# A change to a kernel

A Trainium2 kernel in raw Bass. Each change is traced through the code before it is run; then its result is given, and at the end why.

## The inputs

From the reference program:

~~~python
kernel_name = 'mk_flamingo_gated_d1_seqx_r8_7cd998'
~~~

The reference program's inputs, by name, type and shape:

~~~text
x: float32 [32, 56, 128]
ctx_1024: float32 [32, 1500, 128]
g_xattn: float32 [1]
g_ffn: float32 [1]
L0_xattn_qkv_w: float32 [384, 128]
L0_xattn_qkv_b: float32 [384]
L0_xattn_sa_out_w: float32 [128, 128]
L0_xattn_sa_out_b: float32 [128]
L0_xattn_in_proj_w: float32 [384, 128]
L0_xattn_in_proj_b: float32 [384]
L0_xattn_mha_out_w: float32 [128, 128]
L0_xattn_mha_out_b: float32 [128]
L0_xattn_lin1_w: float32 [512, 128]
L0_xattn_lin1_b: float32 [512]
L0_xattn_lin2_w: float32 [128, 512]
L0_xattn_lin2_b: float32 [128]
L0_xattn_ln1_g: float32 [128]
L0_xattn_ln1_b: float32 [128]
L0_xattn_ln2_g: float32 [128]
L0_xattn_ln2_b: float32 [128]
L0_xattn_ln3_g: float32 [128]
L0_xattn_ln3_b: float32 [128]
L0_ffn_router_w: float32 [4, 128, 4]
L0_ffn_router_b: float32 [4, 4]
L0_ffn_ln_g: float32 [4, 4, 128]
L0_ffn_ln_b: float32 [4, 4, 128]
L0_ffn_w1: float32 [4, 4, 128, 512]
L0_ffn_b1: float32 [4, 4, 512]
L0_ffn_w2: float32 [4, 4, 512, 128]
L0_ffn_b2: float32 [4, 4, 128]
~~~

## The kernel

This version passes the check below. Parts that the changes do not touch are left out, as marked.

~~~python
import concourse.bass as bass
from concourse import mybir
from contextlib import ExitStack
B, NQ, NKEY, C = 32, 56, 1500, 128
HEADS, HD = 8, 16
FF = 512
LAYERS, EXPERTS = 4, 4
TOK = B * NQ
P = 128
TP = PAIR = 2 * NQ
TILES = TOK // TP
KT, KP = 12, 125
QW = HEADS * NQ
STRIPS, SR = 4, 32
GROUPS, GT = 3, 4
KW = NKEY // GROUPS
CB = 8
CW = CB * NQ
CHUNKS = TOK // CW
CT = CW // TP
FT = FF // P
MS = 64.0
SQUARES = 9
COLUMNS = 10 + FT + LAYERS * EXPERTS
ROWS = 3 * P + LAYERS * EXPERTS + 2
EPS = 1e-5
WS = 64.0
def flamingo_block(nc, x, ctx_t, squares, columns, rows, dense, moe_columns, w1, w2, b2, out):
    f32, f16 = mybir.dt.float32, mybir.dt.float16
    ALU, ACT, AX = mybir.AluOpType, mybir.ActivationFunctionType, mybir.AxisListType
    add, sub, mul = ALU.add, ALU.subtract, ALU.mult
    es = ExitStack()
    with es:
        def sb(name, shape, dt=f32):
            return es.enter_context(nc.sbuf_tensor(name, shape, dt))
        def sem(name):
            return es.enter_context(nc.semaphore(name))
# ... lines 38 to 74 left out
        def early(words, dt=f32):
            v = q_region[:, at[0]:at[0] + words]
            at[0] += words
            return v if dt is f32 else v.bitcast(dt)
        k32 = [early(NKEY + 4) for i in range(2)]
        k16 = [early((NKEY + 4) // 2, f16) for i in range(2)]
        v_own = [early(KT * 2 * P).rearrange("p (t h w) -> p t h w", t=KT, h=HEADS) for i in range(2)]
        probs = [early(GT * QW).rearrange("p (s n) -> p s n", s=STRIPS) for i in range(2)]
        t32 = [sb(f"t32_{i}", [P, NKEY]) for i in range(2)]
        t_hi = [sb(f"t_hi{i}", [P, NKEY], f16) for i in range(2)]
        t_gate = sb("t_gate", [P, 1])
        t_lo = [sb(f"t_lo{i}", [P, NKEY], f16) for i in range(2)]
        qo = sb("qo", [P, B, PAIR])
        q16 = [sb(f"q16_{i}", [P, PAIR], f16) for i in range(2)]
        q32 = [sb(f"q32_{i}", [P, PAIR]) for i in range(2)]
        part_max = sb("part_max", [P, STRIPS, GROUPS])
        neg_max = sb("neg_max", [P, STRIPS])
        neg16 = sb("neg16", [P, STRIPS], f16)
        ident16 = sb("ident16", [P, P], f16)
        shift16 = [sb(f"shift16_{i}", [P, PAIR], f16) for i in range(2)]
        o_raw = sb("o_raw", [P, PAIR])
        sums = sb("sums", [P, PAIR])
        inverse = sb("inverse", [P, PAIR])
        w1_raw = sb("w1_raw", [P, EXPERTS, FF])
        w2_raw = sb("w2_raw", [P, EXPERTS * FT, P])
        def region(chunk, words, dt=f32, at=0):
            v = q_region[:, chunk * CB * QW + at:chunk * CB * QW + at + words]
            return v if dt is f32 else v.bitcast(dt)
        EW, HW = EXPERTS * FF // 2, FT * CW
# ... lines 104 to 128 left out
        psum = es.enter_context(nc.psum_tensor("psum", [P, 8, 512], f32))
        bank = [psum[:, i, :] for i in range(8)]
# ... lines 131 to 141 left out
        k_mm, k_done, k16_done, v_mm, v_done = (sem(n) for n in ("k_mm", "k_done", "k16_done", "v_mm", "v_done"))
        max_mm, max_read, neg_found, neg_ready, shift_mm, shift_ready = (
            sem(n) for n in ("max_mm", "max_read", "neg_found", "neg_ready", "shift_mm", "shift_ready"))
# ... lines 145 to 160 left out
        LN_IN, LN_ONE, LN_TWO, LN_THREE, LN_OUTER = range(5)
        LN_SLOT = (0, 1, 0, 1, 2)
        BR = 32
        def chunk(c):
            return slice(CT * c, CT * (c + 1)) if is_int(c) else bass.ds(c * CT, CT)
        def tiles_of(bank_i):
            return bank[bank_i][0:TP, :].rearrange("p (t c) -> p t c", t=CT)
        def units_before(l, g, e):
            return g * EXPERTS + (CHUNKS * EXPERTS * l + e)
# ... lines 170 to 177 left out
        def chained(engine, s, base):
            done = [0]
            def link(ins):
                done[0] += 1
                ins.then_inc(s, 1)
                engine.wait_ge(s, base + done[0])
            return link
        def router_terms(m):
            slot = m % 4
            return e_stds[0:TP, slot, :], lg_biases[0:TP, slot, :, :]
        def routed(m):
            return lg_two[:, m % 2], best_two[:, m % 2], second_two[:, m % 2]
        def follower(l, g):
            if is_int(g, 0):
                return CHUNKS * l + CHUNKS - 1, l, CHUNKS - 1
            if l == LAYERS - 1:
                return None
            return g + (CHUNKS * (l + 1) - 1), l + 1, g - 1
        def late(l, g):
            if l == 0 and g < 2:
                return None
            if is_int(g, 0):
                return follower(l - 1, CHUNKS - 1)
            return follower(l, g - 1)
        def settled(l, g):
            m = CHUNKS * l + g + 1
            return None if m == CHUNKS * LAYERS else (m, m % CHUNKS)
        block = es.enter_context(nc.Block())
        def seq_pairs(engine, step):
            step(0, 0)
            step(1, 1)
# ... lines 209 to 212 left out
            step(B - 1, 1)
        def asked(b):
            c, part = divmod(b - (CB + 1), CB)
            return (c, part) if 0 <= c < CHUNKS - 1 else (None, None)
        ASK_BANK, LAST_BANK = 4, 7
        def dense_bank(c, q):
            return q % 2 if c else (5, 6, 7, 0)[q]
        def dense_back(c):
            return 4 + c % 2
        def is_int(b, v=None):
            return type(b) is int and (v is None or b == v)
        def one(v, b):
            return v[:, b, :] if is_int(b) else v[:, bass.ds(b, 1), :].rearrange("p o w -> p (o w)")
        K_BANKS, V_BANKS, SHIFT_BANK = (7, 7, 6), (7, 7, 7), 5
        M_BANKS = (5, 6) * 6
        MAXES = STRIPS * GROUPS
        PAIRS = MAXES // 2
        @block.sync
        def _(sp):
            x_v = x.rearrange("(t p) c -> p t c", p=TP)
            for c in range(CHUNKS):
                sp.dma_start(x_tm[0:TP, chunk(c), :], x_v[:, chunk(c), :]).then_inc(x_loaded[c], 16)
            for b in range(2):
                sp.dma_start(t32[b][:], ctx_t[b]).then_inc(t_loaded[b], 16)
            sp.dma_start(dense_s[:], dense).then_inc(w_loaded, 16)
            sp.dma_start(moe_columns_s[:], moe_columns).then_inc(moe_loaded, 16)
            sp.dma_start(w1_raw[:], w1[0]).then_inc(w1_loaded, 16)
            sp.dma_start(w2_raw[:], w2[0]).then_inc(w2_loaded, 16)
            for l in range(LAYERS):
                sp.wait_ge(b2_cleared, l + 1)
                for row in (0, BR):
                    sp.dma_start(b2_raw[l][row:row + 1, :], b2[l:l + 1, :]).then_inc(b2_loaded, 16)
            def load_t(b, par):
                sp.wait_ge(t_split, b - 1)
                sp.dma_start(t32[par][:], ctx_t[b] if is_int(b) else ctx_t[bass.ds(b, 1), :, :].rearrange("o p n -> (o p) n")).then_inc(t_loaded[par], 16)
            with sp.Fori(1, B // 2) as i:
                for par in range(2):
                    load_t(i * 2 + par, par)
            for l in range(1, LAYERS):
                sp.wait_ge(w_split, 2 * EXPERTS * l - EXPERTS)
                sp.dma_start(w1_raw[:], w1[l]).then_inc(w1_loaded, 16)
                sp.wait_ge(w_split, 2 * EXPERTS * l)
                sp.dma_start(w2_raw[:], w2[l]).then_inc(w2_loaded, 16)
            out_v = out.rearrange("(t p) c -> p t c", p=TP)
            for g in range(CHUNKS):
                sp.wait_ge(out_ready, g + 1)
                sp.dma_start(out_v[:, chunk(g), :], x_tm[0:TP, chunk(g), :]).then_inc(out_stored, 16)
            sp.wait_ge(out_stored, 16 * CHUNKS)
        @block.gpsimd
        def _(pool):
            steps = [0]
            def step(ins):
                steps[0] += 1
                ins.then_inc(pool_step, 1)
                pool.wait_ge(pool_step, steps[0])
# ... lines 268 to 270 left out
            nc.gpsimd.memset(ones32[:], 1.0).then_inc(consts_made, 1)
            nc.gpsimd.memset(scale_h[:], MS / SR).then_inc(consts_made, 1)
            nc.gpsimd.memset(ones_w[:], 1.0).then_inc(consts_made, 1)
            nc.gpsimd.tensor_copy(ident16[:, :], ident[:, :]).then_inc(consts_made, 1)
            for i in range(2):
                nc.gpsimd.memset(v_own[i][0:KP, :, :, HD:SR], 1.0).then_inc(consts_made, 1)
            for l in range(LAYERS):
                nc.gpsimd.memset(b2_raw[l][:, :], 0.0).then_inc(b2_cleared, 1)
# ... lines 279 to 283 left out
            T = nc.gpsimd.tensor_tensor
            def scale(k, c):
                at = LN_SLOT[k], slice(CT * c, CT * (c + 1))
                pool.wait_ge(var_ready[k], c + 1)
                step(T(ln_scale[0:TP, *at], ln_var[0:TP, *at], neghalf[0:TP, :], ALU.pow))
                T(ln_shift[0:TP, *at], ln_neg[0:TP, *at], ln_scale[0:TP, *at], mul).then_inc(scale_ready[k], 1)
            def t_high(b, par):
                pool.wait_ge(t_loaded[par], 16 * (b // 2 + 1) if is_int(b) else (b - par) * 8 + 16)
                if not (is_int(b) and b < 2):
                    pool.wait_ge(v_mm, (b - 1) * GROUPS)
                T(t_gate[:, :], ones32[:, 0:1], ones32[:, 0:1], mul)
                nc.gpsimd.tensor_scalar(t_hi[par][:, :], t32[par][:, :], ones32[:, 0:1], 1.0, mul, mul).then_inc(t_cast, 1)
            def t_low(b, par):
                pool.wait_ge(t_cast, b + 1)
                T(t_lo[par][:, :], t32[par][:, :], t_hi[par][:, :], sub).then_inc(t_split, 1)
            def key_half(b, par, r):
                pool.wait_ge(k_done, b * GROUPS + (r + 1))
                keys = slice(r * KW, (r + 1) * KW)
                T(k16[par][:, keys], k32[par][:, keys], ones32[:, 0:1].to_broadcast([P, KW]), mul).then_inc(k16_done, 1)
            def query_half(b, par):
                pool.wait_ge(q_done, b // CB + 1 if is_int(b) else CHUNKS)
                nc.gpsimd.tensor_copy(q16[par][:, :], one(qo, b)[:, 0:PAIR]).then_inc(q16_done, 1)
            def query_copy(b, par):
                nc.gpsimd.tensor_copy(q32[par][:, :], one(qo, b)[:, 0:PAIR]).then_inc(q32_done, 1)
            scale(LN_IN, 0)
            scale(LN_IN, 1)
# ... lines 310 to 328 left out
            def residual_bias(c):
                if c == 0:
                    pool.wait_ge(rows_gated, 1)
                    pool.wait_ge(normed[LN_IN], CHUNKS)
                T(x_tm[0:TP, chunk(c), :], x_tm[0:TP, chunk(c), :], b3_row[0:TP, None, :].to_broadcast([TP, CT, P]), add).then_inc(x_biased, 1)
            def divide(b):
                pool.wait_ge(inv_ready, b + 1)
                T(qo[:, b, 0:PAIR], o_raw[:, 0:PAIR], inverse[:, :], mul).then_inc(ctx_done, 1)
            def split_piece(l, k):
                s, e = l % 2, k % EXPERTS
# ... lines 339 to 357 left out
            def sequence(b, par):
                if b < B - 2:
                    t_high(b + 2, par)
                    t_low(b + 2, par)
                    c, part = asked(b)
                    if part == 1:
                        scale(LN_TWO, c)
                    key_half(b + 2, par, 0)
                    query_half(b + 2, par)
                    key_half(b + 2, par, 1)
                    if b:
                        divide(b - 1)
                    key_half(b + 2, par, 2)
                    query_copy(b + 2, par)
                    if b < 2:
                        residual_bias(b)
                else:
                    if b == B - 2:
                        split_ready(0)
                    at = EXPERTS * (b - (B - 2))
                    for k in range(at, at + EXPERTS - 1):
                        split_piece(0, k)
                    divide(b - 1)
                    split_piece(0, at + EXPERTS - 1)
                    residual_bias(b - (B - 2) + 2)
# ... lines 383 to 385 left out
            TS = nc.gpsimd.tensor_scalar
            E_LINKS = 6
# ... lines 388 to 411 left out
            GATE_LINKS = 5
# ... lines 413 to 422 left out
            def weigh_experts(m, g):
# ... lines 424 to 428 left out
                link(T(best[a], best[a], picked[a], add))
                TS(comb_s[a, g, :, :], best[a], 0.5 / WS, None, mul).then_inc(comb_ready, 1)
            pool.wait_ge(w_loaded, 16)
            def first_routing(m):
                normalise_e(m, 0, lambda i: y_tm[0:TP, CT * m + i, :])
# ... lines 434 to 449 left out
            first_routing(3)
            def pieces(l, k0, k1):
                for k in range(k0, k1):
                    split_piece(l + 1, k)
# ... lines 454 to 483 left out
        def _(act):
            for dst, src in fold_loads:
                act.dma_start(dst, src).then_inc(fold_loaded, 16)
            def normalise(k, c, src, dst):
                act.wait_ge(scale_ready[k], c + 1)
                for i in range(CT):
                    t = CT * c + i
                    last = nc.scalar.activation(dst[0:TP, t, :], src(t, i), ACT.Identity, bias=ln_shift[0:TP, LN_SLOT[k], t:t + 1],
                                                scale=ln_scale[0:TP, LN_SLOT[k], t:t + 1])
                last.then_inc(normed[k], 1)
            def gained(c, bank_i, gain, s):
                a = {} if gain is None else {"scale": gain[:, 0:1], "bias": gain[:, 1:2]}
                nc.scalar.activation(f_t[:, c * CW:(c + 1) * CW], bank[bank_i][:, 0:CW], ACT.Identity, **a).then_inc(s, 1)
            def key_copy(b, par, r0=0, r1=GROUPS):
                for r in range(r0, r1):
                    act.wait_ge(k_mm, b * GROUPS + (r + 1))
                    nc.scalar.activation(k32[par][:, r * KW:(r + 1) * KW], bank[K_BANKS[r]][:, 0:KW], ACT.Copy, scale=1.0 / WS).then_inc(k_done, 1)
            def value_copy(b, par, g0=0, g1=GROUPS):
                for g in range(g0, g1):
                    act.wait_ge(v_mm, b * GROUPS + (g + 1))
                    nc.scalar.activation(v_own[par][0:KP, GT * g:GT * (g + 1), :, 0:HD],
                                         bank[V_BANKS[g]][0:KP, :].rearrange("p (t h w) -> p t h w", t=GT, h=HEADS), ACT.Copy, scale=1.0 / WS).then_inc(v_done, 1)
            def input_norm(c):
                normalise(LN_IN, c, lambda t, i: x_tm[0:TP, t, :], y_tm)
            def turned(c):
                act.wait_ge(y_tr, c + 1)
                gained(c, 0, None, y_tr_evac)
            def query_columns(c):
                act.wait_ge(q_mm, c + 1)
                for half in range(2):
                    last = nc.scalar.activation(qo[:, c * CB:(c + 1) * CB, half * NQ:(half + 1) * NQ],
                                                bank[3 + half][:, 0:CW].rearrange("p (b n) -> p b n", b=CB),
                                                ACT.Identity, bias=bq_s[half], scale=HD ** -0.5)
                last.then_inc(q_done, 1)
            def first_norm(c):
                normalise(LN_ONE, c, lambda t, i: z_tm[0:TP, t, :], z_tm)
# ... lines 520 to 522 left out
            turned(1)
            act.wait_ge(fold_loaded, 16 * len(fold_loads))
            nc.scalar.activation(gates, gates, ACT.Tanh).then_inc(gates_done, 1)
            key_copy(0, 0, 0, 1)
# ... lines 527 to 548 left out
            def probabilities(b, g, ring):
                act.wait_ge(score_mm, b * GROUPS + (g + 1))
                if not (is_int(b, 0) and g < 2):
                    act.wait_ge(pv_mm, b * GROUPS + (g - 1))
                nc.scalar.activation(probs[ring][0:KP, :, :], psum[0:KP, 0:STRIPS, 0:QW], ACT.Exp).then_inc(prob_done, 1)
            def copy_sums(b):
                act.wait_ge(pv_mm, b * GROUPS + GROUPS)
                if not is_int(b, 0):
                    act.wait_ge(ctx_done, b)
                nc.scalar.copy(o_raw[:, :], bank[4][:, 0:PAIR]).then_inc(o_copied, 1)
            def tokens_copy(c, bank_i):
                act.wait_ge(ca_back, c + 1)
                nc.scalar.copy(z_tm[0:TP, chunk(c), :], tiles_of(bank_i)).then_inc(ca_copied, 1)
            def second_norm(c):
                normalise(LN_TWO, c, lambda t, i: z_tm[0:TP, t, :], z_tm)
            def second_gained(c, bank_i):
                act.wait_ge(x2_tr, c + 1)
                gained(c, bank_i, ln2_s, x2_tr_evac)
            def dense_hidden(c, q):
                k = c * FT + q
                act.wait_ge(ff1_mm, k + 1)
                nc.scalar.activation(ffh[c][:, q, :], bank[dense_bank(c, q)][:, 0:CW], ACT.Relu, bias=l1b_s[:, q:q + 1]).then_inc(ff1_act, 1)
            def sequence(b, par):
                c, part = asked(b)
                probabilities(b, 0, par)
                if b:
                    copy_sums(b - 1)
                if part == 1:
                    tokens_copy(c, ASK_BANK)
                if part == 3:
                    second_gained(c, ASK_BANK)
                if b < B - 1:
                    value_copy(b + 1, 1 - par, 0, 1)
                probabilities(b, 1, 1 - par)
                if b == B - 1:
                    dense_hidden(0, 0)
                else:
                    value_copy(b + 1, 1 - par, 1, 2)
                    if part == 2:
                        second_norm(c)
                    value_copy(b + 1, 1 - par, 2, 3)
                if b < B - 2:
                    key_copy(b + 2, par, 0, 1)
                probabilities(b, 2, par)
                if b < B - 2:
                    key_copy(b + 2, par, 1, GROUPS)
            for b in range(B):
                sequence(b, b % 2)
            dense_hidden(0, 1)
            dense_hidden(0, 2)
            copy_sums(B - 1)
            nc.scalar.activation(gap[0:TP], gap[0:TP], ACT.Gelu)
            def split_xt(m, g):
                act.wait_ge(xt_mm, m + 1)
                nc.scalar.copy(xt_hi[:, bass.ds(g * CW, CW)], bank[6][:, 0:CW]).then_inc(xthi_done, 1)
            def gate(m):
                act.wait_ge(gap_ready, m + 1)
                nc.scalar.activation(gap[0:TP], gap[0:TP], ACT.Tanh, scale=0.5).then_inc(gate_tanh, 1)
            def bank_tiles(i_bank):
                return lambda t, i: bank[i_bank][0:TP, i * P:(i + 1) * P]
            def third_norm(c):
                normalise(LN_THREE, c, bank_tiles(dense_back(c)), z_tm)
            def outer_norm(c):
                normalise(LN_OUTER, c, lambda t, i: x_tm[0:TP, t, :], y_tm)
# ... lines 613 to 639 left out
                def half(q):
                    act.wait_ge(gelu_done, u * FT + (q + 1))
                    nc.scalar.copy(h_hi[par][:, q, :], h32[par][:, q, :]).then_inc(hhi_done, 1)
# ... lines 643 to 685 left out
        def _(dve):
            steps = [0]
            def step(ins):
                steps[0] += 1
                ins.then_inc(vec_step, 1)
                dve.wait_ge(vec_step, steps[0])
            V = nc.vector
            def variances(k, c, src):
                for i in range(CT):
                    last = V.bn_stats(stats[0:TP, i, :], src(CT * c + i, i))
                step(last)
                for i in range(CT):
                    last = V.bn_aggr(mv[0:TP, i, :], stats[0:TP, i, :])
                step(last)
                at = LN_SLOT[k], slice(CT * c, CT * (c + 1))
                V.tensor_scalar(ln_neg[0:TP, *at], mv[0:TP, :, 0], -1.0, None, mul)
                V.tensor_scalar(ln_var[0:TP, *at], mv[0:TP, :, 1], EPS, None, add).then_inc(var_ready[k], 1)
            def input_statistics(c):
                dve.wait_ge(x_loaded[c], 16)
                variances(LN_IN, c, lambda t, i: x_tm[0:TP, t, :])
            input_statistics(0)
            input_statistics(1)
            input_statistics(2)
            dve.wait_ge(fold_loaded, 16 * len(fold_loads))
            kv = squares_s[:, 5:7, :]
            step(V.tensor_scalar(kv, kv, WS, None, mul))
            step(V.tensor_copy(kv_hi[:], kv))
            V.tensor_tensor(kv_lo[:], kv, kv_hi[:], sub).then_inc(kv_split, 1)
            dve.wait_ge(folds_mm, 1)
# ... lines 715 to 718 left out
            V.tensor_copy(rw_sum[:].rearrange("p l e -> p (l e)"), bank[3][:, 260:276])
            step(V.tensor_scalar(rw_s, rw_s, WS, None, mul))
            step(V.tensor_copy(rw_hi[:], rw_s))
            V.tensor_tensor(rw_lo[:], rw_s, rw_hi[:], sub).then_inc(folds_done, 1)
            dve.wait_ge(folds_done, 2)
            input_statistics(3)
            def maximum(b, j):
                dve.wait_ge(max_mm, b * MAXES + (2 * j + 2))
                r, st = divmod(2 * j, STRIPS)
                V.tensor_reduce(out=part_max[0:PAIR, st:st + 2, r], in_=psum[0:PAIR, 5:7, 0:KW], axis=AX.X, op=ALU.max).then_inc(max_read, 1)
            def shift(b, par):
                dve.wait_ge(max_read, b * PAIRS + PAIRS)
                V.tensor_reduce(out=neg_max[0:PAIR, :], in_=part_max[0:PAIR, :, :], axis=AX.X, op=ALU.max, negate=True).then_inc(neg_found, 1)
                dve.wait_ge(neg_found, b + 1)
                V.tensor_scalar(neg16[0:PAIR, :], neg_max[0:PAIR, :], 1.0 / MS, None, mul).then_inc(neg_ready, 1)
                dve.wait_ge(shift_mm, b + 1)
                V.tensor_copy(shift16[par][:, :], bank[SHIFT_BANK][:, 0:PAIR]).then_inc(shift_ready, 1)
            def copy_b1(l, bank_i):
                dve.wait_ge(b1_mm, l + 1)
                V.tensor_copy(b1_rows[:, :], bank[bank_i][:, :]).then_inc(b1_copied, 1)
            def fold_b1(l, bank_i, at=256):
                dve.wait_ge(b1_turned, l + 1)
                turned = bank[bank_i][:, at:at + EXPERTS * FT].rearrange("p (q e) -> p e q", q=FT)
                V.tensor_tensor(b1_fold[l % 2][:].rearrange("p (e q) -> p e q", e=EXPERTS), turned,
                                b1_s[:, l, :].rearrange("p (e q) -> p e q", e=EXPERTS), add).then_inc(b1_done, 1)
            def attended(c):
                z = z_tm[0:TP, chunk(c), :]
                dve.wait_ge(normed[LN_IN], c + 1)
                if c < 2:
                    step(V.tensor_tensor(z, y_tm[0:TP, chunk(c), :], sa_bias[0:TP, None, :].to_broadcast([TP, CT, P]), add))
                dve.wait_ge(sa_mm, c + 1)
                V.tensor_tensor(z, tiles_of(1), z if c < 2 else y_tm[0:TP, chunk(c), :], add).then_inc(sa_added, 1)
            def first_statistics(c):
                dve.wait_ge(sa_added, c + 1)
                variances(LN_ONE, c, lambda t, i: z_tm[0:TP, t, :])
            def first_gained(c):
                dve.wait_ge(z_tr, c + 1)
                V.tensor_scalar(f_t[:, c * CW:(c + 1) * CW], bank[2][:, 0:CW], ln1_s[:, 0:1], ln1_s[:, 1:2], mul, add).then_inc(z_tr_evac, 1)
# ... lines 757 to 782 left out
            own_sums = [HD + i % HD for i in range(SR)]
            def gather_sums(b):
                dve.wait_ge(o_copied, b + 1)
                V.stream_shuffle(sums[:, :], o_raw[:, :], own_sums).then_inc(sums_ready, 1)
            def invert_sums(b):
                dve.wait_ge(sums_ready, b + 1)
                if b:
                    dve.wait_ge(ctx_done, b)
                V.reciprocal(inverse[:, :], sums[:, :]).then_inc(inv_ready, 1)
            def to_residual(c, bank_i, bias, s):
                V.scalar_tensor_tensor(out=f_t[:, c * CW:(c + 1) * CW], in0=bank[bank_i][:, 0:CW], scalar=bias[:, 0:1],
                                       in1=f_t[:, c * CW:(c + 1) * CW], op0=add, op1=add).then_inc(s, 1)
            def asked_residual(c, bank_i):
                dve.wait_ge(ca_mm, c + 1)
                to_residual(c, bank_i, ca_bias, ca_added)
            def tile_statistics(c):
                dve.wait_ge(ca_copied, c + 1)
                for i in range(CT):
                    last = V.bn_stats(stats[0:TP, i, :], z_tm[0:TP, CT * c + i, :])
                step(last)
            def token_variances(k, c):
                for i in range(CT):
                    last = V.bn_aggr(mv[0:TP, i, :], stats[0:TP, i, :])
                step(last)
                at = LN_SLOT[k], slice(CT * c, CT * (c + 1))
                V.tensor_scalar(ln_neg[0:TP, *at], mv[0:TP, :, 0], -1.0, None, mul)
                V.tensor_scalar(ln_var[0:TP, *at], mv[0:TP, :, 1], EPS, None, add).then_inc(var_ready[k], 1)
            def sequence(b, par):
                more = b < B - 1
                c, part = asked(b)
                for j in range(PAIRS):
                    if more:
                        maximum(b + 1, j)
                    if j == 1:
                        if part == 0:
                            asked_residual(c, ASK_BANK)
                        if part == 1:
                            tile_statistics(c)
                    if b and j == 2:
                        gather_sums(b - 1)
                    if part == 1 and j == 3:
                        token_variances(LN_TWO, c)
                    if b and j == 4:
                        invert_sums(b - 1)
                if more:
                    shift(b + 1, 1 - par)
            def output_bias(l):
                if l == 0:
                    dve.wait_ge(b2_loaded, 16 * 2 * LAYERS)
                rows = slice(0, P)
                step(V.tensor_scalar(b2_raw[l][rows, :], b2_raw[l][rows, :], WS, None, mul))
                step(V.tensor_copy(b2_parts[l][rows, :], b2_raw[l][rows, :]))
                V.tensor_tensor(b2_parts[l][BR:BR + 1, :], b2_raw[l][BR:BR + 1, :], b2_parts[l][BR:BR + 1, :], sub).then_inc(b2_ready, 1)
# ... lines 836 to 841 left out
            def bank_tiles(i_bank):
                return lambda t, i: bank[i_bank][0:TP, i * P:(i + 1) * P]
            def outer_residual(c):
                dve.wait_ge(normed[LN_THREE], c + 1)
                z, xc = z_tm[0:TP, chunk(c), :], x_tm[0:TP, chunk(c), :]
                step(V.tensor_tensor(z, z, g3_row[0:TP, None, :].to_broadcast([TP, CT, P]), mul))
                dve.wait_ge(x_biased, c + 1)
                step(V.tensor_tensor(xc, xc, z, add))
                variances(LN_OUTER, c, lambda t, i: x_tm[0:TP, t, :])
            def e_statistics(m, src):
                if not is_int(m, 0):
                    dve.wait_ge(e_normed, m)
                for i in range(CT):
                    last = V.bn_stats(e_stats_s[0:TP, i, :], src(i))
                last.then_inc(e_stats, 1)
            def split_xt(m, g):
                dve.wait_ge(xthi_done, m + 1)
                V.tensor_tensor(xt_lo[:, bass.ds(g * CW, CW)], bank[6][:, 0:CW], xt_hi[:, bass.ds(g * CW, CW)], sub).then_inc(xtlo_done, 1)
            RANK_LINKS = 5
# ... lines 861 to 884 left out
            def dense_residual(c):
                dve.wait_ge(ff2_mm, c + 1)
                to_residual(c, 2 + c % 2, l2b_s, ff2_added)
            def third_variances(c):
                dve.wait_ge(ff_back, c + 1)
                variances(LN_THREE, c, bank_tiles(dense_back(c)))
            def routing_statistics(c):
                dve.wait_ge(normed[LN_OUTER], c + 1)
                e_statistics(c, lambda i: y_tm[0:TP, CT * c + i, :])
# ... lines 894 to 912 left out
            def low_parts(l, g, e):
                u, par = units_before(l, g, e), e % 2
                for q in range(FT):
                    dve.wait_ge(hhi_done, u * FT + (q + 1))
                    V.tensor_tensor(h_lo[par][:, q, :], h32[par][:, q, :], h_hi[par][:, q, :], sub).then_inc(hlo_done, 1)
# ... lines 918 to 936 left out
            def finish(g):
                V.scalar_tensor_tensor(out=x_tm[0:TP, chunk(g), :], in0=y_grp[0:TP],
                                       scalar=gates[0:TP, 1:2], in1=x_tm[0:TP, chunk(g), :], op0=mul, op1=add).then_inc(out_ready, 1)
# ... lines 940 to 1002 left out
        def _(pe):
            def mm(dst, lhs, rhs, start=True, stop=True):
                return nc.tensor.matmul(dst, lhs, rhs, start=start, stop=stop)
            pe.wait_ge(fold_loaded, 16 * len(fold_loads))
            pe.wait_ge(consts_made, 6)
            mm(bank[3][:, 0:128], sa_wv_s, sa_wot_s)
# ... lines 1009 to 1012 left out
            def to_features(c, src, bank_i, s):
                for i in range(CT):
                    last = nc.tensor.transpose(bank[bank_i][:, i * TP:(i + 1) * TP], src[0:TP, CT * c + i, :], ident[0:TP, 0:TP])
                last.then_inc(s, 1)
            def to_tokens(c, bank_i, s):
                for i in range(CT):
                    t = CT * c + i
                    last = nc.tensor.transpose(bank[bank_i][0:TP, i * P:(i + 1) * P], f_t[:, t * TP:(t + 1) * TP], ident[:])
                last.then_inc(s, 1)
            def queries(c):
                if c == 0:
                    pe.wait_ge(folds_done, 2)
                else:
                    pe.wait_ge(q_done, c)
                for half in range(2):
                    last = mm(bank[3 + half][:, 0:CW], wq_s[half], f_t[:, c * CW:(c + 1) * CW])
                last.then_inc(q_mm, 1)
            def key_rows(b, par, r):
                if r == 0:
                    pe.wait_ge(t_split, b + 1)
                dst, keys = bank[K_BANKS[r]][:, 0:KW], slice(r * KW, (r + 1) * KW)
                mm(dst, kv_hi[:, 0, :], t_hi[par][:, keys], True, False)
                mm(dst, kv_hi[:, 0, :], t_lo[par][:, keys], False, False)
                mm(dst, kv_lo[:, 0, :], t_hi[par][:, keys], False, True).then_inc(k_mm, 1)
            def value_tiles(b, par, g, i0=0, i1=GT):
                for i in range(i0, i1):
                    t = GT * g + i
                    dst, keys = bank[V_BANKS[g]][0:KP, i * P:(i + 1) * P], slice(t * KP, (t + 1) * KP)
                    mm(dst, t_hi[par][:, keys], kv_hi[:, 1, :], True, False)
                    mm(dst, t_hi[par][:, keys], kv_lo[:, 1, :], False, False)
                    last = mm(dst, t_lo[par][:, keys], kv_hi[:, 1, :], False, True)
                if i1 == GT:
                    last.then_inc(v_mm, 1)
            def maximum(b, par, k):
                r, st = divmod(k, STRIPS)
                rows = slice(st * SR, (st + 1) * SR)
                if k == 0:
                    pe.wait_ge(q16_done, b + 1)
                if st == 0:
                    pe.wait_ge(k16_done, b * GROUPS + (r + 1))
                mm(bank[M_BANKS[k]][0:PAIR, 0:KW], q16[par][rows, :], k16[par][rows, r * KW:(r + 1) * KW]).then_inc(max_mm, 1)
            def spread_shift(b):
                pe.wait_ge(neg_ready, b + 1)
                for st in range(STRIPS):
                    last = mm(bank[SHIFT_BANK][st * SR:(st + 1) * SR, 0:PAIR], neg16[0:PAIR, st:st + 1].to_broadcast([PAIR, SR]),
                              ident16[0:PAIR, 0:PAIR])
                last.then_inc(shift_mm, 1)
            def scores(b, par, g):
                if g == 0:
                    pe.wait_ge(q32_done, b + 1)
                    pe.wait_ge(shift_ready, b + 1)
                if not (is_int(b, 0) and g == 0):
                    pe.wait_ge(prob_done, b * GROUPS + g)
                for st in range(STRIPS):
                    rows = slice(st * SR, (st + 1) * SR)
                    nc.tensor.matmul(bank[st][0:KP, 0:QW].rearrange("p (t n) -> p t n", t=GT), scale_h[rows, 0:KP],
                                     shift16[par][rows, None, :].to_broadcast([SR, GT, PAIR]), start=True, stop=False)
                for i in range(GT):
                    t = GT * g + i
                    for st in range(STRIPS):
                        rows = slice(st * SR, (st + 1) * SR)
                        last = mm(bank[st][0:KP, i * PAIR:(i + 1) * PAIR], k32[par][rows, t * KP:(t + 1) * KP],
                                  q32[par][rows, :], False, i == GT - 1)
                last.then_inc(score_mm, 1)
            def weighted(b, par, g, ring, i0=0, i1=GT):
                if i0 == 0:
                    pe.wait_ge(prob_done, b * GROUPS + (g + 1))
                    if g == 0:
                        pe.wait_ge(v_done, b * GROUPS + GROUPS)
                        if not is_int(b, 0):
                            pe.wait_ge(o_copied, b)
                for i in range(i0, i1):
                    t = GT * g + i
                    for half in range(2):
                        for st in range(STRIPS):
                            last = nc.tensor.matmul(bank[4][st * SR:(st + 1) * SR, half * NQ:(half + 1) * NQ], v_own[par][0:KP, t, 2 * st + half, :],
                                                    probs[ring][0:KP, st, i * PAIR + half * NQ:i * PAIR + (half + 1) * NQ],
                                                    start=t == 0 and half == 0, stop=t == KT - 1, skip_group_check=True)
                if i1 == GT:
                    last.then_inc(pv_mm, 1)
# ... lines 1093 to 1100 left out
            def fold_b1_columns(l, bank_i, at=256):
                pe.wait_ge(b1_copied, l + 1)
                for q in range(FT):
                    dst = bank[bank_i][:, at + q * EXPERTS:at + (q + 1) * EXPERTS]
                    last = mm(dst, b1_rows[:, q * P:(q + 1) * P], ident[:, :].rearrange("p (e r) -> p e r", e=EXPERTS)[:, :, 0:1])
                last.then_inc(b1_turned, 1)
            def turn_input(c):
                pe.wait_ge(normed[LN_IN], c + 1)
                if c:
                    pe.wait_ge(y_tr_evac, c)
                to_features(c, y_tm, 0, y_tr)
# ... lines 1112 to 1124 left out
            def turn_first(c):
                pe.wait_ge(normed[LN_ONE], c + 1)
                if c:
                    pe.wait_ge(z_tr_evac, c)
                to_features(c, z_tm, 2, z_tr)
            def ask(c):
                pe.wait_ge(z_tr_evac, c + 1)
                queries(c)
            def first_maxima(k):
                if k:
                    pe.wait_ge(max_read, k // 2)
                else:
                    pe.wait_ge(k_done, GROUPS)
                maximum(0, 0, k)
                maximum(0, 0, k + 1)
            def first_values(g):
                pe.wait_ge(k_done, 2) if g == 0 else pe.wait_ge(v_done, g)
                value_tiles(0, 0, g)
            turn_input(0)
            turn_input(1)
            attend_self(0)
            pe.wait_ge(kv_split, 1)
            key_rows(0, 0, 0)
            attend_self(1)
            pe.wait_ge(k_done, 1)
            key_rows(0, 0, 1)
            key_rows(0, 0, 2)
# ... lines 1152 to 1167 left out
            turn_first(2)
            pe.wait_ge(v_done, GROUPS)
            key_rows(1, 1, 0)
            first_maxima(6)
            ask(2)
            first_maxima(8)
            turn_first(3)
            pe.wait_ge(k_done, GROUPS + 1)
            key_rows(1, 1, 1)
            fold_b1_columns(0, 0)
# ... lines 1178 to 1183 left out
            def project(c, bank_i):
                pe.wait_ge(ctx_done, (c + 1) * CB)
                for k in range(2):
                    last = mm(bank[bank_i][:, 0:CW], wo_s[k], qo[:, c * CB:(c + 1) * CB, k * NQ:(k + 1) * NQ], k == 0, k == 1)
                last.then_inc(ca_mm, 1)
            def asked_tokens(c, bank_i):
                pe.wait_ge(ca_added, c + 1)
                to_tokens(c, bank_i, ca_back)
            def asked_features(c, bank_i):
                pe.wait_ge(normed[LN_TWO], c + 1)
                to_features(c, z_tm, bank_i, x2_tr)
            def dense_rows(c, q):
                k = c * FT + q
                if q == 0:
                    if c == 0:
                        pe.wait_ge(w_loaded, 16)
                    pe.wait_ge(x2_tr_evac, c + 1)
                if k == 4:
                    pe.wait_ge(ff1_act, 4)
                if k >= 6:
                    pe.wait_ge(ff1_act, k - 1)
                mm(bank[dense_bank(c, q)][:, 0:CW], l1_s[:, q * P:(q + 1) * P], f_t[:, c * CW:(c + 1) * CW]).then_inc(ff1_mm, 1)
# ... lines 1206 to 1212 left out
            def dense_tokens(c):
                pe.wait_ge(ff2_added, c + 1)
                if c == 0:
                    pe.wait_ge(o_copied, B)
                if c >= 2:
                    pe.wait_ge(normed[LN_THREE], c - 1)
                to_tokens(c, dense_back(c), ff_back)
            def sequence(b, par):
                more, keys = not is_int(b, B - 1), not (is_int(b) and b >= B - 2)
                def maxima(k):
                    if k == 0:
                        pe.wait_ge(k_done, b * GROUPS + 2 * GROUPS)
                    else:
                        pe.wait_ge(max_read, (b + 1) * PAIRS + k // 2)
                    maximum(b + 1, 1 - par, k)
                    maximum(b + 1, 1 - par, k + 1)
                scores(b, par, 0)
                if more:
                    maxima(0)
                if not is_int(b, 0):
                    weighted(b - 1, 1 - par, 2, 1 - par)
                if more:
                    value_tiles(b + 1, 1 - par, 0, 0, 2)
                    maxima(2)
                    c, part = asked(b)
                    if part == 0:
                        pe.wait_ge(o_copied, b)
                        project(c, ASK_BANK)
                    if part == 1:
                        pe.wait_ge(o_copied, b)
                        asked_tokens(c, ASK_BANK)
                    if part == 3:
                        pe.wait_ge(o_copied, b)
                        asked_features(c, ASK_BANK)
                    value_tiles(b + 1, 1 - par, 0, 2, 4)
                else:
                    dense_rows(0, 0)
                scores(b, par, 1)
                if more:
                    maxima(4)
                    pe.wait_ge(v_done, b * GROUPS + (GROUPS + 1))
                    value_tiles(b + 1, 1 - par, 1)
                    c, part = asked(b)
                    if part == 0:
                        pe.wait_ge(ca_added, c + 1)
                    if part == 1:
                        pe.wait_ge(ca_copied, c + 1)
                    if part == 3:
                        pe.wait_ge(x2_tr_evac, c + 1)
                weighted(b, par, 0, par, 0, 2)
                if more:
                    maxima(6)
                weighted(b, par, 0, par, 2, 4)
                if not more:
                    dense_rows(0, 1)
                if more:
                    pe.wait_ge(v_done, b * GROUPS + (GROUPS + 2))
                    value_tiles(b + 1, 1 - par, 2)
                    maxima(8)
                scores(b, par, 2)
                if keys:
                    pe.wait_ge(v_done, b * GROUPS + 2 * GROUPS)
                    key_rows(b + 2, par, 0)
                if more:
                    maxima(10)
                weighted(b, par, 1, 1 - par)
                if not more:
                    dense_rows(0, 2)
                if keys:
                    pe.wait_ge(k_done, b * GROUPS + (2 * GROUPS + 1))
                    key_rows(b + 2, par, 1)
                if more:
                    spread_shift(b + 1)
                if keys:
                    key_rows(b + 2, par, 2)
            for b in range(B):
                sequence(b, b % 2)
            weighted(B - 1, 1, 2, 1)
            def transposes_e(m, g):
                pe.wait_ge(e_normed, m + 1)
                if not is_int(m, 0):
# ... lines 1294 to 1335 left out
            def hidden(l, g, e):
# ... lines 1337 to 1340 left out
                for q in range(FT):
# ... lines 1342 to 1345 left out
                    mm(dst, w1_hi[s][:, w], xt_lo[:, toks], False, False)
                    mm(dst, w1_lo[s][:, w], xt_hi[:, toks], False, True).then_inc(hid_mm, 1)
            def output(l, g, e):
                u, s, par = units_before(l, g, e), l % 2, e % 2
# ... lines 1350 to 1412 left out
_OUT = (B, NQ, C)
def kernel(**inputs):
# ... lines 1415 to 1422 left out
    def own_heads(w, half):
        keep = _np.arange(C) // HD % 2 == half
        return _np.where(keep, w, _np.zeros_like(w))
    def own_rows(half):
        w, at = _np.zeros((P, C), out_w.dtype), out_w.T.reshape(4, 2, HD, C)
        for st in range(4):
            w[32 * st:32 * st + HD] = at[st, half]
        return w
# ... lines 1431 to 1454 left out
    for name, v in layout.items():
        v = _np.ascontiguousarray(v)
        arrays[f"in_{name}"] = v
        args.append(nc.dram_tensor(f"in_{name}", v.shape, _mybir.dt.from_np(v.dtype), kind="ExternalInput").ap())
    args.append(nc.dram_tensor("out", (TOK, C), _mybir.dt.float32, kind="ExternalOutput").ap())
# ... lines 1460 to 1463 left out
~~~

## The check

Each version is built for the chip and then run in the instruction-level simulator with its race detector on. The run must end, and the outputs must be finite and agree with the reference within bounds. A version can fail by a data race, a semaphore race, a deadlock, NaN or inf, wrong values, a read of memory that it has not written, or a refusal by the build. The simulator fills memory that was never written with NaN and refuses most reads of bytes that still belong to an earlier tile.

## Change 1, to the kernel above

~~~diff
--- before.py
+++ after.py
@@ -87,7 +87,7 @@
         qo = sb("qo", [P, B, PAIR])
         q16 = [sb(f"q16_{i}", [P, PAIR], f16) for i in range(2)]
         q32 = [sb(f"q32_{i}", [P, PAIR]) for i in range(2)]
-        part_max = sb("part_max", [P, STRIPS, GROUPS])
+        part_max = sb("part_max", [P, STRIPS, GROUPS + 1])
         neg_max = sb("neg_max", [P, STRIPS])
         neg16 = sb("neg16", [P, STRIPS], f16)
         ident16 = sb("ident16", [P, P], f16)
@@ -223,10 +223,16 @@
             return type(b) is int and (v is None or b == v)
         def one(v, b):
             return v[:, b, :] if is_int(b) else v[:, bass.ds(b, 1), :].rearrange("p o w -> p (o w)")
-        K_BANKS, V_BANKS, SHIFT_BANK = (7, 7, 6), (7, 7, 7), 5
-        M_BANKS = (5, 6) * 6
-        MAXES = STRIPS * GROUPS
-        PAIRS = MAXES // 2
+        V_BANKS, SHIFT_BANK, MAX_BANK = (7, 7, 7), 5, 5
+        def key_banks(b):
+            return (7, 7, 6) if b < 2 else (7, 6, 7)
+        def max_pieces(b):
+            if b == 0:
+                return [(st, r, r * KW, (r + 1) * KW) for r in range(GROUPS) for st in (0, 2)]
+            return [(0, 0, 0, 330), (2, 0, 0, 500), (0, 1, 330, 660), (2, 1, 500, 1000),
+                    (0, 3, 990, 1500), (0, 2, 660, 990), (2, 2, 1000, 1500)]
+        def pieces_until(b):
+            return 0 if b == 0 else len(max_pieces(0)) + (b - 1) * len(max_pieces(1))
         @block.sync
         def _(sp):
             x_v = x.rearrange("(t p) c -> p t c", p=TP)
@@ -497,7 +503,7 @@
             def key_copy(b, par, r0=0, r1=GROUPS):
                 for r in range(r0, r1):
                     act.wait_ge(k_mm, b * GROUPS + (r + 1))
-                    nc.scalar.activation(k32[par][:, r * KW:(r + 1) * KW], bank[K_BANKS[r]][:, 0:KW], ACT.Copy, scale=1.0 / WS).then_inc(k_done, 1)
+                    nc.scalar.activation(k32[par][:, r * KW:(r + 1) * KW], bank[key_banks(b)[r]][:, 0:KW], ACT.Copy, scale=1.0 / WS).then_inc(k_done, 1)
             def value_copy(b, par, g0=0, g1=GROUPS):
                 for g in range(g0, g1):
                     act.wait_ge(v_mm, b * GROUPS + (g + 1))
@@ -573,12 +579,12 @@
                 probabilities(b, 0, par)
                 if b:
                     copy_sums(b - 1)
+                if b < B - 1:
+                    value_copy(b + 1, 1 - par, 0, 1)
                 if part == 1:
                     tokens_copy(c, ASK_BANK)
                 if part == 3:
                     second_gained(c, ASK_BANK)
-                if b < B - 1:
-                    value_copy(b + 1, 1 - par, 0, 1)
                 probabilities(b, 1, 1 - par)
                 if b == B - 1:
                     dense_hidden(0, 0)
@@ -587,11 +593,9 @@
                     if part == 2:
                         second_norm(c)
                     value_copy(b + 1, 1 - par, 2, 3)
-                if b < B - 2:
-                    key_copy(b + 2, par, 0, 1)
                 probabilities(b, 2, par)
                 if b < B - 2:
-                    key_copy(b + 2, par, 1, GROUPS)
+                    key_copy(b + 2, par)
             for b in range(B):
                 sequence(b, b % 2)
             dense_hidden(0, 1)
@@ -703,6 +707,7 @@
             def input_statistics(c):
                 dve.wait_ge(x_loaded[c], 16)
                 variances(LN_IN, c, lambda t, i: x_tm[0:TP, t, :])
+            step(V.memset(part_max[:], -3.0e38))
             input_statistics(0)
             input_statistics(1)
             input_statistics(2)
@@ -723,11 +728,12 @@
             dve.wait_ge(folds_done, 2)
             input_statistics(3)
             def maximum(b, j):
-                dve.wait_ge(max_mm, b * MAXES + (2 * j + 2))
-                r, st = divmod(2 * j, STRIPS)
-                V.tensor_reduce(out=part_max[0:PAIR, st:st + 2, r], in_=psum[0:PAIR, 5:7, 0:KW], axis=AX.X, op=ALU.max).then_inc(max_read, 1)
+                st, slot, k0, k1 = max_pieces(b)[j]
+                dve.wait_ge(max_mm, 2 * (pieces_until(b) + j + 1))
+                V.tensor_reduce(out=part_max[0:PAIR, st:st + 2, slot], in_=psum[0:PAIR, MAX_BANK:MAX_BANK + 2, 0:k1 - k0],
+                                axis=AX.X, op=ALU.max).then_inc(max_read, 1)
             def shift(b, par):
-                dve.wait_ge(max_read, b * PAIRS + PAIRS)
+                dve.wait_ge(max_read, pieces_until(b + 1))
                 V.tensor_reduce(out=neg_max[0:PAIR, :], in_=part_max[0:PAIR, :, :], axis=AX.X, op=ALU.max, negate=True).then_inc(neg_found, 1)
                 dve.wait_ge(neg_found, b + 1)
                 V.tensor_scalar(neg16[0:PAIR, :], neg_max[0:PAIR, :], 1.0 / MS, None, mul).then_inc(neg_ready, 1)
@@ -810,20 +816,20 @@
             def sequence(b, par):
                 more = b < B - 1
                 c, part = asked(b)
-                for j in range(PAIRS):
+                for j in range(len(max_pieces(1))):
                     if more:
                         maximum(b + 1, j)
-                    if j == 1:
+                    if b and j == 1:
+                        gather_sums(b - 1)
+                    if j == 2:
                         if part == 0:
                             asked_residual(c, ASK_BANK)
                         if part == 1:
                             tile_statistics(c)
-                    if b and j == 2:
-                        gather_sums(b - 1)
-                    if part == 1 and j == 3:
+                    if b and j == 3:
+                        invert_sums(b - 1)
+                    if part == 1 and j == 4:
                         token_variances(LN_TWO, c)
-                    if b and j == 4:
-                        invert_sums(b - 1)
                 if more:
                     shift(b + 1, 1 - par)
             def output_bias(l):
@@ -1030,7 +1036,7 @@
             def key_rows(b, par, r):
                 if r == 0:
                     pe.wait_ge(t_split, b + 1)
-                dst, keys = bank[K_BANKS[r]][:, 0:KW], slice(r * KW, (r + 1) * KW)
+                dst, keys = bank[key_banks(b)[r]][:, 0:KW], slice(r * KW, (r + 1) * KW)
                 mm(dst, kv_hi[:, 0, :], t_hi[par][:, keys], True, False)
                 mm(dst, kv_hi[:, 0, :], t_lo[par][:, keys], False, False)
                 mm(dst, kv_lo[:, 0, :], t_hi[par][:, keys], False, True).then_inc(k_mm, 1)
@@ -1043,14 +1049,16 @@
                     last = mm(dst, t_lo[par][:, keys], kv_hi[:, 1, :], False, True)
                 if i1 == GT:
                     last.then_inc(v_mm, 1)
-            def maximum(b, par, k):
-                r, st = divmod(k, STRIPS)
-                rows = slice(st * SR, (st + 1) * SR)
-                if k == 0:
+            def maxima(b, par, j):
+                st, slot, k0, k1 = max_pieces(b)[j]
+                if j:
+                    pe.wait_ge(max_read, pieces_until(b) + j)
+                else:
                     pe.wait_ge(q16_done, b + 1)
-                if st == 0:
-                    pe.wait_ge(k16_done, b * GROUPS + (r + 1))
-                mm(bank[M_BANKS[k]][0:PAIR, 0:KW], q16[par][rows, :], k16[par][rows, r * KW:(r + 1) * KW]).then_inc(max_mm, 1)
+                pe.wait_ge(k16_done, b * GROUPS + (k1 + KW - 1) // KW)
+                for i in range(2):
+                    rows = slice((st + i) * SR, (st + i + 1) * SR)
+                    mm(bank[MAX_BANK + i][0:PAIR, 0:k1 - k0], q16[par][rows, :], k16[par][rows, k0:k1]).then_inc(max_mm, 1)
             def spread_shift(b):
                 pe.wait_ge(neg_ready, b + 1)
                 for st in range(STRIPS):
@@ -1131,12 +1139,9 @@
                 pe.wait_ge(z_tr_evac, c + 1)
                 queries(c)
             def first_maxima(k):
-                if k:
-                    pe.wait_ge(max_read, k // 2)
-                else:
+                if k == 0:
                     pe.wait_ge(k_done, GROUPS)
-                maximum(0, 0, k)
-                maximum(0, 0, k + 1)
+                maxima(0, 0, k // 2)
             def first_values(g):
                 pe.wait_ge(k_done, 2) if g == 0 else pe.wait_ge(v_done, g)
                 value_tiles(0, 0, g)
@@ -1219,22 +1224,25 @@
                 to_tokens(c, dense_back(c), ff_back)
             def sequence(b, par):
                 more, keys = not is_int(b, B - 1), not (is_int(b) and b >= B - 2)
-                def maxima(k):
-                    if k == 0:
-                        pe.wait_ge(k_done, b * GROUPS + 2 * GROUPS)
-                    else:
-                        pe.wait_ge(max_read, (b + 1) * PAIRS + k // 2)
-                    maximum(b + 1, 1 - par, k)
-                    maximum(b + 1, 1 - par, k + 1)
+                def next_maxima(j):
+                    if j == 0:
+                        pe.wait_ge(k_done, (b + 1) * GROUPS + (2 if b else GROUPS))
+                    maxima(b + 1, 1 - par, j)
+                c, part = asked(b)
+                if more and b:
+                    pe.wait_ge(shift_ready, b + 1)
+                    next_maxima(0)
                 scores(b, par, 0)
                 if more:
-                    maxima(0)
-                if not is_int(b, 0):
+                    next_maxima(1 if b else 0)
+                if b:
                     weighted(b - 1, 1 - par, 2, 1 - par)
                 if more:
+                    pe.wait_ge(k_done, (b + 2) * GROUPS)
                     value_tiles(b + 1, 1 - par, 0, 0, 2)
-                    maxima(2)
-                    c, part = asked(b)
+                    if not b:
+                        next_maxima(1)
+                    value_tiles(b + 1, 1 - par, 0, 2, 4)
                     if part == 0:
                         pe.wait_ge(o_copied, b)
                         project(c, ASK_BANK)
@@ -1244,46 +1252,44 @@
                     if part == 3:
                         pe.wait_ge(o_copied, b)
                         asked_features(c, ASK_BANK)
-                    value_tiles(b + 1, 1 - par, 0, 2, 4)
+                    next_maxima(2)
                 else:
                     dense_rows(0, 0)
                 scores(b, par, 1)
                 if more:
-                    maxima(4)
+                    next_maxima(3)
                     pe.wait_ge(v_done, b * GROUPS + (GROUPS + 1))
                     value_tiles(b + 1, 1 - par, 1)
-                    c, part = asked(b)
                     if part == 0:
                         pe.wait_ge(ca_added, c + 1)
                     if part == 1:
                         pe.wait_ge(ca_copied, c + 1)
                     if part == 3:
                         pe.wait_ge(x2_tr_evac, c + 1)
-                weighted(b, par, 0, par, 0, 2)
-                if more:
-                    maxima(6)
-                weighted(b, par, 0, par, 2, 4)
+                weighted(b, par, 0, par)
                 if not more:
                     dense_rows(0, 1)
                 if more:
+                    next_maxima(4)
                     pe.wait_ge(v_done, b * GROUPS + (GROUPS + 2))
                     value_tiles(b + 1, 1 - par, 2)
-                    maxima(8)
+                    next_maxima(5)
                 scores(b, par, 2)
+                if more:
+                    next_maxima(6)
                 if keys:
                     pe.wait_ge(v_done, b * GROUPS + 2 * GROUPS)
                     key_rows(b + 2, par, 0)
-                if more:
-                    maxima(10)
                 weighted(b, par, 1, 1 - par)
                 if not more:
                     dense_rows(0, 2)
                 if keys:
-                    pe.wait_ge(k_done, b * GROUPS + (2 * GROUPS + 1))
+                    pe.wait_ge(max_read, pieces_until(b + 2))
                     key_rows(b + 2, par, 1)
                 if more:
                     spread_shift(b + 1)
                 if keys:
+                    pe.wait_ge(k_done, b * GROUPS + (2 * GROUPS + 1))
                     key_rows(b + 2, par, 2)
             for b in range(B):
                 sequence(b, b % 2)
~~~

### Trace

1. Hunks in order.
 - `part_max` grows from 3 to 4 slots.
 - `K_BANKS`, `M_BANKS`, `MAXES` and `PAIRS` go. `key_banks(b)`, `MAX_BANK`, `max_pieces(b)` and `pieces_until(b)` arrive.
 - ScalarE `key_copy` takes its bank from `key_banks(b)`. In its `sequence`, `value_copy(b+1, .., 0, 1)` precedes the asked work, and all three key copies follow `probabilities(b, 2)`.
 - VectorE adds a `memset` of `part_max`. `maximum` and `shift` use new counts. The loop has 7 trips, with gather at 1, asked work at 2, invert at 3 and token variances at 4.
 - TensorE `key_rows` changes bank, `maxima` replaces `maximum`, `first_maxima` is adapted and `sequence` is reordered with new `k_done`, `max_read` and `shift_ready` waits.

2. Coverage. For b=0 there are 6 pieces, strips (0,1) and (2,3) over three 500-key ranges. For b>=1, strips 0,1 take 0-330, 330-660, 990-1500 and 660-990. Strips 2,3 take 0-500, 500-1000 and 1000-1500. All 1500 keys are covered for each strip. The widest piece is 510 fp32, or 2040 bytes, inside one 2048-byte bank. The output `[112, 2]` matches an input `[112, 2, w]` reduced on X.

3. Is slot 3 read unwritten? At b=0 no piece writes it, and strips 2,3 never do. `step(V.memset(part_max[:], -3.0e38))` writes it first, and the step waits on `vec_step`. The value is finite and smaller than any real score, so the max is unchanged. The growth is 16 bytes per partition.

4. Counts. `pieces_until` gives 0, 6, 13, and 223 for b=32. TensorE increments `max_mm` twice per piece, and VectorE waits for `2 * (pieces_until(b) + j + 1)`: for b=0, j=5, 12; for b=1, j=0, 14, and j=6, 26; for b=31, j=6, 446. `shift(0)` waits `max_read` 6, `shift(1)` 13. Both piece loops use the same list order. These agree.

5. k16 reads across halves. The wait is `b * GROUPS + (k1 + KW - 1) // KW`: 330 and 500 give 1; 660, 1000 and 990 give 2; 1500 gives 3. Every key up to k1 has been cast. The fp16 starts (330 at byte 660) are element aligned. Overwriting `k16[par]` for b+2 needs `k_done` of b+2, hence `k_mm` of b+2, which follows the maxima of b on TensorE. The Trainium skill (TensorE) states that matmuls start and complete in program order.

6. Banks 5 and 6 between pieces. For j>0 the wait is `max_read >= pieces_until(b) + j`, so the previous pair has been read. This also separates row tiles writing one bank: the two matmuls of a piece use different row tiles but banks 5 and 6, and the next piece waits for the read. The Trainium skill (PSUM) warns of different row tiles in one bank × quadrant; that case does not arise here.

7. Bank 5 for j=0, which has no `max_read` wait. Could the shift still be unread? In sequence(b>=1), `pe.wait_ge(shift_ready, b + 1)` precedes `next_maxima(0)`. At b=0 `scores(0, 0, 0)` waits `shift_ready` 1 first. At the end `spread_shift(b+1)` waits `neg_ready`, set after all pieces have been read. Ordered.

8. Bank 6 with keys. In sequence(b), `key_rows(b+2, par, 1)` writes bank 6 after `max_read >= pieces_until(b+2)`, all pieces of b+1. For b=1 that is 20 (6+7+7), and batches 0 to 2 amount to 20. The next sequence's `next_maxima(0)` waits `k_done >= (b'+1)*3 + 2`: for b'=1, 8, which is batch 2 through r=1. At b'=0 the keys of batch 1 use bank 6 for r=2, and the wait is 6, all three. At b'=30 it is 95. Every reuse has a wait.

9. Bank 7. `key_rows(b+2, 0)` waits `v_done` 3b+6, all values of b+1. `key_rows(b+2, 2)` waits `k_done` 3b+7, r=0 of b+2. `value_tiles(b+1, 0)` waits `k_done` 3(b+2), all keys of b+1. Later value groups keep their `v_done` waits. For b=30 the key wait is 96, reached by batch 31's copies.

10. Earlier `value_copy` on ScalarE: could it overwrite `v_own[1-par]` in use? It waits `v_mm` 3(b+1)+1, and those tiles are issued after `weighted(b-1, .., 2)`. The last reader has completed. `key_copy` into `k32[par]` waits on `k_mm`, issued after `scores(b, par, 2)`. Closed.

11. Can the new order deadlock at an asked step? Take b=9, c=0, part 0. TensorE runs pieces 0 and 1, `weighted(8, 2)`, the four value tiles, then waits `o_copied` 9 and `ctx_done` 8. `divide(7)` belongs to GpSimd sequence 8 and needs the VectorE invert at j=3 of its sequence 8, already fed by TensorE sequence 8. `copy_sums(8)` needs `pv_mm` 27 and `ctx_done` 8. `project` precedes piece 2 on TensorE. VectorE does `gather_sums(8)` after piece 1, then piece 2, then `asked_residual`. TensorE's piece 3 needs only the piece 2 read, and `ca_added` is awaited after it. No cycle.

12. Part 1, b=10. `asked_tokens` follows value group 0, so ScalarE's moved `value_copy` before `tokens_copy` is satisfied. VectorE's `tile_statistics` follows piece 2, also issued after the transpose. `token_variances` follows piece 4, which needs k16 third 3 of batch 11, cast in GpSimd sequence 9. GpSimd's `scale(LN_TWO, 0)` waits for it before `key_half(12, 0)`, needed only in the next sequence. `key_rows(12, 0)` needs `t_split`, issued before that scale. Part 3: `asked_features` precedes piece 2, and ScalarE reads after the value copy; `x2_tr_evac` is awaited before `weighted(b, 0)` touches bank 4.

13. End of each sequence. ScalarE's key copies wait behind `probabilities(b, 2)`, which needs `score_mm` 3b+3 and `pv_mm` 3b+1, both issued before `key_rows`. `key_rows(b+2, 1)` waits on piece 6, which VectorE reaches without GpSimd's sequence b. The invert at j=3 needs `ctx_done` b-1, from GpSimd sequence b-1. No cycle.

14. First and last. At b=0 the piece order is 0; half the values; 1; the rest; 2; then 3 to 6 as elsewhere. The k16 thirds of batch 1 come from left-out prologue lines, since `sequence` starts at b+2. At b=31 no maxima run. `dense_rows` banks 5, 6 and 7 are free by `shift_ready` 32, `k_done` 96 and `v_done` 96. VectorE's loop still gathers and inverts batch 30 at j=1 and j=3.

15. The prologue calls of `first_maxima` and VectorE `maximum(0, j)` are partly left out. For b=0 strip, slot, banks and counts equal the old ones, and `first_maxima(6)` waits `max_read` 3 as before. Whether a left-out line names a removed constant cannot be seen and is not assumed.

16. Forecast. No fault was found. The riskiest new access is the keys' second range in bank 6, between two batches' maxima. It is closed by `pe.wait_ge(max_read, pieces_until(b + 2))` on entry and by `pe.wait_ge(k_done, (b + 1) * GROUPS + (2 if b else GROUPS))` on exit. The version is expected to pass.

Verdict before the run: it passes the check (chance of passing: 87 in 100).

### Result

The version passed the check. It also gave the right result on a Trainium2 chip.

## Why change 1 passed

A near version failed with a data race:

~~~text
PsumBankConflict: PSUM bank conflict (core 0): PE WRITE(psum) and the earlier DVE READ(psum) both use PSUM bank 5, partitions 0-31, and nothing orders them: the earlier instruction is DVE instruction #125 and engine PE is only synchronized with DVE instructions through #124.
Prior Instruction I-3942 : DVE TensorCopy wait:S[shift_mm]>=2 out=[dt.float16@shift16_1_set:[[112, 128], [1, 112]]] in=[dt.float32@psum_set+2560:[[4096, 128], [1, 112]]]  update:S[shift_ready]++1
[cut]
~~~

From that version to this one:

~~~diff
--- before.py
+++ after.py
@@ -1231,4 +1231,5 @@
                 c, part = asked(b)
                 if more and b:
+                    pe.wait_ge(shift_ready, b + 1)
                     next_maxima(0)
                 scores(b, par, 0)
~~~

The change moves piece 0 of the next batch in front of `scores(b, par, 0)`. In the kernel before, `maxima(0)` came after `scores`, whose `pe.wait_ge(shift_ready, b + 1)` protected it. Bank 5 serves both as `SHIFT_BANK` and `MAX_BANK`, and `maxima` has no `max_read` wait for `j` = 0. The other waits on the path through `next_maxima(0)` at b=1 (`k_done` 8, `q16_done` 3, `k16_done` 7) do not count the VectorE copy `V.tensor_copy(shift16[par][:, :], bank[SHIFT_BANK][:, 0:PAIR])`. The added `pe.wait_ge(shift_ready, b + 1)` before `next_maxima(0)` does.

The near version differs only by lacking that line. Its message names the VectorE TensorCopy waiting `S[shift_mm]>=2`, reading `psum_set+2560` (5 × 512, bank 5) into `shift16_1`: the shift of batch 1. The TensorE write is not identified. It is likely the first matmul of `next_maxima(0)` in `sequence(1)`, issued before `scores(1, 1, 0)` waits for `shift_ready` 2. TensorE was synchronized only through VectorE #124, likely the `neg_ready` instruction that `spread_shift` waits for.

The rule comes from the message and from the Trainium skill (PSUM): two engines must not touch one bank × quadrant at once. The skill says this raises `PSUM_COLLISION` on the chip. The near version was not run there.

The trace in hindsight. The forecast was right. Step 7 decided it: it asked whether the shift in bank 5 could still be unread, and closed this with the very line that the near version lacks. Step 16 instead ranked the keys in bank 6 as the riskiest access. Step 8's waits for them recount correctly: `max_read` 20 for b=1, `k_done` 8 and 95.



Step 15 rested on left-out prologue lines, and step 14 on them for the k16 thirds of batch 1. The simulator pass settles for that run that no left-out line uses a removed name, that the prologue is ordered, and that the asked steps traced in 11 to 13 do not deadlock.

To carry over. When a PSUM write is moved ahead of a block in a raw Bass kernel, list the waits inside that block which used to cover it. For a bank with two uses, check that the writer waits for the last reader of the other use.
